# A change to a kernel

A Trainium2 kernel in Tile. Each change is traced through the code before it is run; then its result is given, and at the end why.

## The inputs

From the reference program:

~~~python
kernel_name = 'mk_hybrid_d1_jaxref_r8_bd9ab5'
~~~

The reference program's inputs, by name, type and shape:

~~~text
L0_attn_a_x: float32 [4, 1024, 256]
L0_attn_a_lora_start_indices: int32 [4]
L0_attn_a_Wq: float32 [256, 256]
L0_attn_a_Aq: float32 [4, 16, 256]
L0_attn_a_Bq: float32 [4, 256, 16]
L0_attn_a_Wk: float32 [256, 256]
L0_attn_a_Ak: float32 [4, 16, 256]
L0_attn_a_Bk: float32 [4, 256, 16]
L0_attn_a_Wv: float32 [256, 256]
L0_attn_a_Av: float32 [4, 16, 256]
L0_attn_a_Bv: float32 [4, 256, 16]
L0_attn_a_Wo: float32 [256, 256]
L0_attn_a_Ao: float32 [4, 16, 256]
L0_attn_a_Bo: float32 [4, 256, 16]
L0_attn_b_w_in: float32 [256, 1288]
L0_attn_b_conv_w: float32 [768, 4]
L0_attn_b_conv_b: float32 [768]
L0_attn_b_dt_bias: float32 [8]
L0_attn_b_A_log: float32 [8]
L0_attn_b_D: float32 [8]
L0_attn_b_norm_w: float32 [512]
L0_attn_b_w_out: float32 [512, 256]
L0_ffn_Wr: float32 [256, 4]
L0_ffn_br: float32 [4]
L0_ffn_Wg: float32 [4, 256, 1024]
L0_ffn_Wu: float32 [4, 256, 1024]
L0_ffn_Wd: float32 [4, 1024, 256]
~~~

## The kernel

This version passes the check below. Parts that the changes do not touch are left out, as marked.

~~~python
import math
from contextlib import ExitStack
from itertools import chain, count
import numpy as np
import concourse.bass as bass
import concourse.tile as tile
from concourse import mybir
from concourse._compat import with_exitstack
F32 = mybir.dt.float32
F32R = mybir.dt.float32r
I32 = mybir.dt.int32
AF = mybir.ActivationFunctionType
ALU = mybir.AluOpType
AX = mybir.AxisListType
P = 128
NB, SEQ, D = 4, 1024, 256
NBLK = SEQ // P
NH, DK = 16, 16
HG = NH // 4
NLORA, RANK = 4, 16
LR = NLORA * RANK
NE, DFF = 4, 1024
DIN, DST, DCONV, NMH, HD = 512, 128, 4, 8, 64
NCC = (DIN + 2 * DST) // P
EPS = 1e-5
MASKED = -1e30
TB = 512
NTOK = NB * SEQ
W_ROW = 2 * D + 2
FT = 256
NT = NTOK // FT + NE - 1
REG = NTOK + FT
OOB = 1 << 24
def bcast(ap, axis, n):
    a = ap.unsqueeze(axis)
    shape = list(a.shape)
    shape[axis] = n
    return a.to_broadcast(shape)
@with_exitstack
def hybrid_block(ctx: ExitStack, tc: tile.TileContext, t, out: bass.AP):
    nc = tc.nc
    keep = ctx.enter_context(tc.tile_pool(name="keep", bufs=1))
    psum_now = {}
    def psum_pool(name, two, one):
        pool = tc.tile_pool(name=name, bufs=1, space=bass.MemoryType.PSUM)
        psum_now.update(two=two, one=one)
        return pool
    def ps2(name):
        return psum_now["pool"].tile([P, 2, 512], F32, tag="two", name=name, bufs=psum_now["two"])
    def ps1(name):
        return psum_now["pool"].tile([P, 512], F32, tag="one", name=name, bufs=psum_now["one"])
    mats = keep.tile([P, 2, P], F32, tag="mats", name="mats")
    nc.sync.dma_start(mats, t["mats"].rearrange("m p c -> p m c"))
    ident, tri = mats[:, 0, :], mats[:, 1, :]
    ones = keep.tile([P, P], F32, tag="ones", name="ones")
    nc.vector.memset(ones, 1.0)
    wr = keep.tile([P, 2, NE], F32, tag="wr", name="wr")
    br = keep.tile([P, NE], F32, tag="br", name="br")
    nc.gpsimd.dma_start(wr, t["Wr"].rearrange("(k p) e -> p k e", p=P))
    nc.gpsimd.dma_start(br, t["br"].partition_broadcast(P))
    def counted(shape, pattern, name, base=0, by_partition=0):
        i = keep.tile([P, *shape], I32, tag=f"{name}_i", name=f"{name}_i")
        nc.gpsimd.iota(i, pattern=pattern, base=base, channel_multiplier=by_partition)
        f = keep.tile([P, *shape], F32, tag=name, name=name)
        nc.vector.tensor_copy(f, i)
        return f
# ... lines 67 to 71 left out
    token_no = keep.tile([P, NTOK // P], I32, tag="token_no", name="token_no")
    nc.gpsimd.iota(token_no, pattern=[[P, NTOK // P]], base=0, channel_multiplier=1)
    goes_on = keep.tile([P, NE, 4], F32, tag="goes_on", name="goes_on")
    nc.vector.memset(goes_on, 1.0)
    nc.vector.memset(goes_on[:, :, 0:1], 0.0)
    def evacuate(n, dst, src):
        if n % 2:
            nc.scalar.copy(dst, src)
        else:
            nc.vector.tensor_copy(dst, src)
    def rsqrt(v, name):
        n = v.shape[1]
        bits = keep.tile([P, n], I32, tag=f"rs_bits{n}", name=f"rs_bits_{name}", bufs=2)
        y = bits.bitcast(F32)
        u = keep.tile([P, n], F32, tag=f"rs_u{n}", name=f"rs_u_{name}", bufs=2)
        nc.vector.tensor_single_scalar(bits, v.bitcast(I32), 1, op=ALU.logical_shift_right)
        nc.vector.tensor_scalar(bits, bits, -1.0, float(0x5F3759DF), op0=ALU.mult, op1=ALU.add)
        for i in range(3):
            nc.vector.tensor_tensor(u, y, y, ALU.mult)
            nc.vector.scalar_tensor_tensor(u, u, -0.5, v, op0=ALU.mult, op1=ALU.mult)
            nc.vector.scalar_tensor_tensor(v if i == 2 else y, u, 1.5, y, op0=ALU.add, op1=ALU.mult)
    def silu2(dst, src, t):
        nc.scalar.activation(t, src, AF.Tanh, scale=0.5)
        nc.vector.scalar_tensor_tensor(dst, t, 1.0, src, op0=ALU.add, op1=ALU.mult)
    def layernorm(pool, xs, xln, name):
        n = xs.shape[1]
        stats = pool.tile([P, n, 6], F32, tag="ln_stats", name=f"stats_{name}", bufs=2)
        mv = pool.tile([P, n, 2], F32, tag="ln_mv", name=f"mv_{name}", bufs=2)
        rstd = pool.tile([P, n], F32, tag="ln_rstd", name=f"rstd_{name}", bufs=2)
# ... lines 101 to 105 left out
        shift = pool.tile([P, n], F32, tag="ln_shift", name=f"shift_{name}", bufs=2)
# ... lines 107 to 111 left out
    def transposed(xln, dst, name):
        for k in range(2):
            pt = ps1(f"xT_{name}_{k}")
            for i in range(4):
                nc.tensor.transpose(pt[:, i * P : (i + 1) * P], xln[:, i, k * P : (k + 1) * P], ident)
            evacuate(k, dst[:, k, :], pt)
    sorted_rows = tc.dram_tile([NE * REG, W_ROW], F32, name="sorted_rows")
    x_mid = tc.dram_tile([NTOK, D], F32, name="x_mid")
    blank = keep.tile([P, W_ROW // 2], F32, tag="blank", name="blank")
    nc.vector.memset(blank, 0.0)
    def fill():
        for r in range(0, NE * REG, 1024):
            nc.sync.dma_start(
                sorted_rows[r : r + 1024, :].rearrange("(p i) (h w) -> p (i h) w", p=P, h=2), bcast(blank, 1, 16)
            )
            yield
    def apart(write):
        tc.declare_no_dep(write.ins, group=counts["group"], reason="rows of its own")
        tc.add_to_no_dep_group(counts["group"], write.ins)
        counts["writes"].append(write.ins.name)
    def after_writes(gather):
        for written in counts["writes"]:
            tc.add_manual_dep(
                gather.ins,
                written,
                mybir.DependencyInfo(mybir.DependencyClass.Sync, mybir.DependencyReason.DATA),
                reason="its rows",
            )
    def small(shape, tag, name, dtype=F32, bufs=2):
        return keep.tile([P, *shape], dtype, tag=tag, name=f"{tag}_{name}", bufs=bufs)
    def new_rows(name):
        return rows_from["pool"].tile([P, 4, W_ROW], F32, tag="rows", name=f"rows_{name}", bufs=rows_from["bufs"])
    rows_from = {}
    counts = {}
    def reset_counts(name):
        counts.update(group=f"rows_{name}", writes=[])
        for what, tag in (("now", "count"), ("done", "done")):
            counts[what] = small([NE], tag, name)
            nc.vector.memset(counts[what], 0.0)
    def send(rows, tok0, name):
        for _ in send_parts(rows, tok0, name):
            pass
    def send_parts(rows, tok0, name):
        xln = rows[:, :, 0:D]
# ... lines 156 to 188 left out
        before, now = counts["now"], small([NE], "count", name)
# ... lines 190 to 209 left out
        slot = small([4], "slot", name)
        nc.vector.tensor_reduce(slot, place, axis=AX.X, op=ALU.add)
        slot_i = small([4], "slot_i", name, I32)
        nc.vector.tensor_copy(slot_i, slot)
        for i in range(4):
            apart(
                nc.gpsimd.indirect_dma_start(
                    out=sorted_rows,
                    out_offset=bass.IndirectOffsetOnAxis(ap=slot_i[:, i : i + 1], axis=0),
                    in_=rows[:, i, :],
                    in_offset=None,
                )
            )
    def tile_table(name, n_tiles, last):
        cnt, done = counts["now"], counts["done"]
        n_i = small([NE], "n_i", name, I32)
        n_t = small([NE], "n_t", name)
        nc.vector.tensor_single_scalar(n_t, cnt, float(FT - 1 if last else 0), op=ALU.add)
        nc.vector.tensor_copy(n_i, n_t)
        nc.vector.tensor_single_scalar(n_i, n_i, FT.bit_length() - 1, op=ALU.logical_shift_right)
        nc.vector.tensor_copy(n_t, n_i)
        nc.vector.tensor_tensor(n_t, n_t, done, ALU.subtract)
        end = small([NE], "end", name)
        nc.vector.tensor_tensor_scan(end, ones[:, 0:NE], n_t, 0.0, op0=ALU.mult, op1=ALU.add)
        first = small([NE], "first", name)
        nc.vector.tensor_tensor(first, end, n_t, ALU.subtract)
        def table(tag):
            return small([NT, NE], tag, name, bufs=1)[:, 0:n_tiles, :]
        tiles = bcast(tile_no[:, 0:n_tiles], 2, NE)
        is_in, j, part = table("is_in"), table("j"), table("part")
        nc.vector.tensor_tensor(is_in, tiles, bcast(end, 1, n_tiles), ALU.is_lt)
        nc.vector.tensor_tensor(j, tiles, bcast(first, 1, n_tiles), ALU.subtract)
        nc.vector.tensor_single_scalar(part, j, 0.0, op=ALU.is_ge)
        nc.vector.tensor_tensor(is_in, is_in, part, ALU.mult)
        nc.vector.tensor_tensor(j, j, bcast(done, 1, n_tiles), ALU.add)
        nc.vector.tensor_single_scalar(j, j, float(FT), op=ALU.mult)
        def summed(value, tag):
            r = small([NT], tag, name)[:, 0:n_tiles]
            nc.vector.tensor_tensor(part, value, is_in, ALU.mult)
            nc.vector.tensor_reduce(r, part, axis=AX.X, op=ALU.add)
            return r
        expert = summed(bcast(which, 1, n_tiles), "expert")
        left = table("left")
        nc.vector.tensor_tensor(left, bcast(cnt, 1, n_tiles), j, ALU.subtract)
        limit = summed(left, "limit")
        nc.vector.tensor_tensor(left, j, bcast(region, 1, n_tiles), ALU.add)
        nc.vector.tensor_single_scalar(left, left, 1.0, op=ALU.add)
        row = summed(left, "row")
        steer = small([2, NT], "steer", name, I32)
        nc.vector.tensor_copy(steer[:, 0, 0:n_tiles], expert)
        nc.vector.tensor_copy(steer[:, 1, 0:n_tiles], row)
        over = small([NT, FT // P], "over", name, bufs=1)[:, 0:n_tiles, :]
        nc.vector.tensor_tensor(over, in_tile[:, 0:n_tiles, :], bcast(limit, 2, FT // P), ALU.is_ge)
        nc.vector.tensor_single_scalar(over, over, float(OOB), op=ALU.mult)
        over_i = small([NT, FT // P], "over_i", name, I32)
        nc.vector.tensor_copy(over_i[:, 0:n_tiles, :], over)
        if not last:
            taken, now = small([NE], "taken", name), small([NE], "done", name)
            nc.vector.tensor_scalar(taken, first, -1.0, float(n_tiles), op0=ALU.mult, op1=ALU.add)
            nc.vector.tensor_single_scalar(taken, taken, 0.0, op=ALU.max)
            nc.vector.tensor_tensor(taken, taken, n_t, ALU.min)
            nc.vector.tensor_tensor(now, done, taken, ALU.add)
            counts["done"] = now
            return steer, None, over_i
        slots = small([NT, FT // P], "slots", name, bufs=1)[:, 0:n_tiles, :]
        slots_i = small([NT, FT // P], "slots_i", name, I32, bufs=1)
        nc.vector.tensor_tensor(slots, in_tile[:, 0:n_tiles, :], bcast(row, 2, FT // P), ALU.add)
        nc.vector.tensor_tensor(slots_i[:, 0:n_tiles, :], slots, over, ALU.add)
        left_i = small([1], "left_i", name, I32)
        nc.vector.tensor_copy(left_i, end[:, NE - 1 :])
        counts["left"] = left_i
        return steer, slots_i, over_i
    pf = ctx.enter_context(tc.tile_pool(name="ffn", bufs=1))
    ffn_bufs = dict(t_rows=2, t_xT=2, t_h=4, t_to=2)
    w_places, w_taken = [(pf, 3)] * 3, count()
    def ffn_tile(n, table, dst, name):
        steer, slots, over = table
        def mine(shape, tag, name, dtype=F32):
            return pf.tile([P, *shape], dtype, tag=tag, name=f"{tag}_{name}", bufs=ffn_bufs[tag])
        def weight(shape, which):
            pool, bufs = w_places[next(w_taken) % len(w_places)]
            return pool.tile([P, *shape], F32, tag="t_w", name=f"t_{which}_{name}", bufs=bufs)
        rows = mine([FT // P, W_ROW], "t_rows", name)
        e = nc.sync.value_load(steer[0:1, 0, n : n + 1], min_val=0, max_val=NE - 1)
        if slots is None:
            row = nc.sync.value_load(steer[0:1, 1, n : n + 1], min_val=0, max_val=NE * REG - FT)
            after_writes(nc.sync.dma_start(rows, sorted_rows[bass.ds(row, FT), :].rearrange("(i p) w -> p i w", p=P)))
        else:
            nc.gpsimd.memset(rows, 0.0)
            for i in range(FT // P):
                after_writes(
                    nc.gpsimd.indirect_dma_start(
                        out=rows[:, i, :],
                        out_offset=None,
                        in_=sorted_rows,
                        in_offset=bass.IndirectOffsetOnAxis(ap=slots[:, n, i : i + 1], axis=0),
                        bounds_check=NE * REG - 1,
                        oob_is_err=False,
                    )
                )
        w = {}
        for which in ("Wg", "Wu"):
            w[which] = weight([2, DFF], which)
            nc.sync.dma_start(
                w[which], t[which].rearrange("e d f -> (e d) f")[bass.ds(e * D, D), :].rearrange("(k p) f -> p k f", p=P)
            )
        yield
        pt = ps1(f"xT_{name}").rearrange("p (k i c) -> p k i c", k=2, i=2)
        for i in range(FT // P):
            for k in range(2):
                nc.tensor.transpose(pt[:, k, i, :], rows[:, i, k * P : (k + 1) * P], ident)
        xT = mine([2, FT], "t_xT", name)
        nc.vector.tensor_copy(xT.rearrange("p k (i c) -> p k i c", i=2), pt)
        yield
        wd = weight([DFF // P, D], "Wd")
        nc.sync.dma_start(
            wd, t["Wd"].rearrange("e f d -> (e f) d")[bass.ds(e * DFF, DFF), :].rearrange("(f p) d -> p f d", p=P)
        )
        hs = []
        for q in range(DFF // P // 2):
            gu = ps2(f"gu_{name}_{q}").rearrange("p f (w c) -> p f w c", w=2)
            for i in range(2):
                f = 2 * q + i
                for j, which in enumerate(("Wg", "Wu")):
                    for k in range(2):
                        nc.tensor.matmul(
                            gu[:, i, j, :], w[which][:, k, f * P : (f + 1) * P], xT[:, k, :], start=(k == 0), stop=(k == 1)
                        )
            h = mine([2, FT], "t_h", f"{name}_{q}")
            silu2(h, gu[:, :, 0, :], h)
            nc.vector.scalar_tensor_tensor(h, h, 0.5, gu[:, :, 1, :], op0=ALU.mult, op1=ALU.mult)
            hs.append(h)
            yield
        xo = rows[:, :, D : 2 * D]
        to = mine([FT // P], "t_to", name, I32)
        nc.gpsimd.tensor_tensor(to, rows[:, :, 2 * D + 1].bitcast(I32), over[:, n, :], ALU.add)
        for i in range(FT // P):
            y = ps1(f"y_{name}_{i}")[:, 0:D]
            for f in range(DFF // P):
                nc.tensor.matmul(
                    y,
                    hs[f // 2][:, f % 2, i * P : (i + 1) * P],
                    wd[:, f, :],
                    start=(f == 0),
                    stop=(f == DFF // P - 1),
                )
            nc.vector.scalar_tensor_tensor(
                xo[:, i, :], y, rows[:, i, 2 * D : 2 * D + 1], xo[:, i, :], op0=ALU.mult, op1=ALU.add
            )
            nc.gpsimd.indirect_dma_start(
                out=dst,
                out_offset=bass.IndirectOffsetOnAxis(ap=to[:, i : i + 1], axis=0),
                in_=xo[:, i, :],
                in_offset=None,
                bounds_check=NTOK - 1,
                oob_is_err=False,
            )
            yield
    def full_tiles(n):
        return max(0, -(-(n - NE * (FT - 1)) // FT))
    def one_by_one(n_tiles, dst, name):
        table = tile_table(name, n_tiles, last=False)
        tiles = [ffn_tile(n, table, dst, f"{name}_{n}") for n in range(n_tiles)]
        if tiles:
            next(tiles[0])
            yield
            yield
            yield
        for now, after in zip(tiles, [*tiles[1:], iter(())]):
            for q in range(1 + DFF // P // 2):
                next(now)
                if q == DFF // P // 2:
                    next(after, None)
                yield
            for _ in range(FT // P):
                next(now)
                yield
    def ffn_some(n_tiles, dst, name):
        yield from in_turn(n_tiles, tile_table(name, n_tiles, last=False), dst, name)
    def in_turn(n_tiles, table, dst, name):
        yield from in_turn_of([ffn_tile(n, table, dst, f"{name}_{n}") for n in range(n_tiles)], iter(()))
    def in_turn_of(tiles, last):
        next(tiles[0])
        yield
        next(tiles[0])
        for now, after in zip(tiles, [*tiles[1:], last]):
            for q in range(DFF // P // 2):
                yield
                next(now)
                if q == 0:
                    next(after, None)
            if after is not last:
                next(after)
            for _ in range(FT // P):
                yield
                next(now)
    def ffn_rest(n_tiles, dst, name):
        table = tile_table(name, n_tiles, last=True)
        n_sure = n_tiles - (NE - 1)
        tiles = [ffn_tile(n, table, dst, f"{name}_{n}") for n in range(n_tiles)]
        yield from in_turn_of(tiles[: n_sure], tiles[n_sure])
        engines = [mybir.EngineType.PE, mybir.EngineType.Activation, mybir.EngineType.DVE, mybir.EngineType.Pool, mybir.EngineType.SP]
        left = nc.values_load(counts["left"][0:1, 0:1], engines=engines, min_val=0, max_val=NT)
        for n in range(n_sure, n_tiles):
            with tc.If(left > n):
                for _ in tiles[n]:
                    pass
            if n + 1 < n_tiles:
                next(tiles[n + 1])
    def attention(pa):
        def loaded(shape, tag, src, engine, dtype=F32):
            w = pa.tile(shape, dtype, tag=tag, name=tag)
            engine.dma_start(w, src)
            return w
        starts_i = loaded([LR, NLORA], "starts_i", t["starts"].partition_broadcast(LR), nc.scalar, I32)
        owner = loaded([LR, 1], "owner", t["owner"], nc.scalar)
        bt_qkv = loaded([LR, HG, 3, 64], "bt_qkv", t["b_qkv"], nc.scalar)
        a_qkv = loaded([LR, 3, D], "a_qkv", t["a_qkv"], nc.scalar)
        rope = amats = bt_o = a_o = wo = None
        def load_more():
            nonlocal rope, amats, bt_o, a_o, wo
            rope = loaded([P, NBLK, 2, DK], "rope", t["rope"].rearrange("(n p) w e -> p n w e", p=P), nc.sync)
            amats = loaded([P, P], "amats", t["amats"][0], nc.sync)
            bt_o = loaded([LR, D], "bt_o", t["b_o"], nc.sync)
            a_o = loaded([LR, D], "a_o", t["a_o"], nc.sync)
            wo = loaded([P, 2, D], "wo", t["w_o"].rearrange("(k p) o -> p k o", p=P), nc.sync)
        starts = pa.tile([LR, NLORA], F32, tag="starts", name="starts")
        nc.vector.tensor_copy(starts, starts_i)
        below = pa.tile([LR, NB, NLORA], F32, tag="below", name="below")
        for b in range(NB):
            nc.vector.tensor_single_scalar(below[:, b, :], starts, float(b), op=ALU.is_le)
        ids = pa.tile([LR, NB], F32, tag="ids", name="ids")
        nc.vector.tensor_reduce(ids, below, axis=AX.X, op=ALU.add)
        nc.vector.tensor_scalar(ids, ids, -1.0, 0.0, op0=ALU.add, op1=ALU.max)
        msk = pa.tile([LR, NB], F32, tag="msk", name="msk")
        nc.vector.tensor_scalar(msk, ids, owner[:, 0:1], None, op0=ALU.is_equal)
        sels = []
        for p in range(2):
            w = pa.tile([P, P], F32, tag="sel", name=f"sel_{p}", bufs=2)
            nc.gpsimd.memset(w, 0.0)
            for a in range(2):
                nc.gpsimd.memset(w[64 * a + 32 * p : 64 * a + 32 * p + 2, :], 1.0)
            r = pa.tile([P, P], F32R, tag="sel_r", name=f"sel_r_{p}", bufs=2)
            nc.vector.tensor_copy(r, w)
            sels.append(r)
        vs = []
        for i in range(3):
            v = pa.tile([P, NBLK, 3 * (DK + 1) + 32], F32, tag=f"v{i}", name=f"v{i}")
            nc.gpsimd.memset(v, 0.0)
            nc.vector.memset(v[:, :, DK : 4 * (DK + 1) : DK + 1], 1.0)
            vs.append(v)
        mm = pa.tile([P, 4, P], F32, tag="mm", name="mm")
        nc.gpsimd.memset(mm, 0.0)
        dens = tc.dram_tile([NB * HG * 2, 4 * 512], F32, name="dens")
        def merge(b, weff):
            btm = pa.tile([LR, HG, 3, 64], F32, tag="btm", name=f"btm_{b}")
            nc.vector.tensor_scalar_mul(btm, bt_qkv, msk[:, b : b + 1])
            for k in range(2):
                pm = ps2(f"merge_{b}_{k}")
                for h in range(2):
                    for w in range(3):
                        nc.tensor.matmul(
                            pm[:, h, 0:384].rearrange("p (c w e) -> p c w e", c=2, w=3)[:, :, w, :],
                            a_qkv[:, w, k * P : (k + 1) * P],
                            btm[:, 2 * h : 2 * h + 2, w, :],
                            start=True,
                            stop=True,
                        )
                nc.vector.tensor_tensor(
                    weff[:, k, :].rearrange("p (h o) -> p h o", h=2),
                    pm[:, :, 0:384],
                    weff[:, k, :].rearrange("p (h o) -> p h o", h=2),
                    ALU.add,
                )
            return weff
        def merge_o(b):
            btmo = pa.tile([LR, D], F32, tag="btmo", name=f"btmo_{b}")
            nc.vector.tensor_scalar_mul(btmo, bt_o, msk[:, b : b + 1])
            weffo = pa.tile([P, 2, D], F32, tag="weffo", name=f"weffo_{b}")
            pm = ps1(f"mergeo_{b}").rearrange("p (k o) -> p k o", k=2)
            for k in range(2):
                nc.tensor.matmul(pm[:, k, :], a_o[:, k * P : (k + 1) * P], btmo, start=True, stop=True)
            nc.vector.tensor_tensor(weffo, pm, wo, ALU.add)
            return weffo
        class Batch:
            pass
        batches = {}
        def begin(b):
            B = batches[b] = Batch()
            B.xT = pa.tile([P, 2, SEQ], F32, tag="xT", name=f"xT_{b}")
            B.o = [pa.tile([P, SEQ], F32, tag="o", name=f"o_{b}_{k}", bufs=3) for k in range(2)]
            for g in range(2):
                other = b == 0 and g == 1
                xln = pa.tile([P, 4, D], F32, tag="pe" if other else "x", name=f"x_{b}_{g}", bufs=4 if other else 1)
                nc.sync.dma_start(xln, t["x"][b, g * TB : (g + 1) * TB].rearrange("(n p) d -> p n d", p=P))
                if g == 0:
                    weff = pa.tile([P, 2, HG * 192], F32, tag="weff", name=f"weff_{b}")
                    nc.sync.dma_start(weff, t["w_qkv"].rearrange("(k p) o -> p k o", p=P))
                if b == 0:
                    yield
                layernorm(pa, xln, xln, f"a{b}_{g}")
                if g == 0:
                    B.weff = merge(b, weff)
                yield
                transposed(xln, B.xT[:, :, g * 512 : (g + 1) * 512], f"a{b}_{g}")
                yield
        def finish(b, g):
            B = batches[b]
            rows = new_rows(f"a{b}_{g}")
            nc.sync.dma_start(
                rows[:, :, D : 2 * D], t["x"][b, g * TB : (g + 1) * TB].rearrange("(n p) d -> p n d", p=P)
            )
            if g == 0:
                B.weffo = merge_o(b)
            yield
            for bp in range(2):
                po = ps1(f"po_{b}_{g}_{bp}").rearrange("p (n o) -> p n o", n=2)
                for i in range(2):
                    tok = slice((4 * g + 2 * bp + i) * P, (4 * g + 2 * bp + i + 1) * P)
                    for k in range(2):
                        nc.tensor.matmul(po[:, i, :], B.o[k][:, tok], B.weffo[:, k, :], start=(k == 0), stop=(k == 1))
                xs = rows[:, 2 * bp : 2 * bp + 2, D : 2 * D]
                nc.vector.tensor_tensor(xs, po, xs, ALU.add)
            yield
            yield from send_parts(rows, b * SEQ + g * TB, f"a{b}_{g}")
            yield
        def one_of_two(name):
            return ps2(name)[:, 0, :]
        one_now = one_of_two
        class Heads:
            def __init__(self, n):
                self.n, self.b, self.c = n, n // HG, n % HG
                self.name = f"{self.b}_{self.c}"
                self.v = vs[n % 3]
                self.q, self.k, self.mneg, self.qtok, self.ktok = {}, {}, {}, {}, {}
                self.mx = None
            def project(self, bp, by=nc.gpsimd):
                B, name = batches[self.b], f"{self.name}_{bp}"
                blks = slice(2 * bp, 2 * bp + 2)
                pp = one_now(f"qkv_{name}").rearrange("p (n o) -> p n o", n=2)
                for i in range(2):
                    tok = slice((2 * bp + i) * P, (2 * bp + i + 1) * P)
                    for k in range(2):
                        nc.tensor.matmul(
                            pp[:, i, 0:192],
                            B.xT[:, k, tok],
                            B.weff[:, k, self.c * 192 : (self.c + 1) * 192],
                            start=(k == 0),
                            stop=(k == 1),
                        )
                nc.scalar.copy(
                    self.v[:, blks, 0 : 4 * (DK + 1)].rearrange("p n (j e) -> p n j e", j=4)[:, :, :, 0:DK],
                    pp[:, :, 128:192].rearrange("p n (j e) -> p n j e", j=4),
                )
                qk = pa.tile([P, 2, 8, DK], F32, tag="qk", name=f"qk_{name}", bufs=2)
                nc.scalar.copy(qk.rearrange("p n j e -> p n (j e)"), pp[:, :, 0:128])
                t1 = pa.tile([P, 2, 8, DK], F32, tag="rope1", name=f"rope1_{name}", bufs=2)
                t2 = pa.tile([P, 2, 8, DK], F32, tag="rope2", name=f"rope2_{name}")
                by.tensor_tensor(t1, qk, bcast(rope[:, blks, 0, :], 2, 8), ALU.mult)
                qkp = qk.rearrange("p n j (e w) -> p n j e w", w=2)
                t2p = t2.rearrange("p n j (e w) -> p n j e w", w=2)
                sinp = rope[:, blks, 1, :].rearrange("p n (e w) -> p n e w", w=2)
                for w in range(2):
                    by.tensor_tensor(
                        t2p[:, :, :, :, w], qkp[:, :, :, :, 1 - w], bcast(sinp[:, :, :, w], 2, 8), ALU.mult
                    )
                by.tensor_tensor(t1, t1, t2, ALU.add)
                tok = {}
                for which, (tag, his, los) in enumerate((("qtok", (0, 3), (1, 2)), ("ktok", (0, 2), (1, 3)))):
                    w = pa.tile([P, 2, 4, 4, DK], F32, tag=tag, name=f"{tag}_{name}", bufs=2 + 2 * which)
                    r = t1[:, :, 4 * which : 4 * which + 4, :]
                    for n in range(2):
                        wn = w[:, :, :, his[0] : his[1] + 1 : his[1] - his[0], :]
                        nc.scalar.copy(wn[:, n].bitcast(F32R), bcast(r[:, n], 2, 2))
                    for n in range(2):
                        wn = w[:, :, :, los[0] : los[1] + 1 : los[1] - los[0], :]
                        by.tensor_tensor(wn[:, n], bcast(r[:, n], 2, 2), bcast(w[:, n, :, 0, :], 2, 2), ALU.subtract)
                    tok[tag] = w
                self.qtok[bp], self.ktok[bp] = tok["qtok"], tok["ktok"]
            def turn(self, half, which, p):
                src, dst = ((self.qtok, self.q), (self.ktok, self.k))[which]
                pt = one_now(f"turn_{self.name}_{half}_{which}_{p}")
                for i in range(4):
                    nc.tensor.transpose(
                        pt[:, i * P : (i + 1) * P],
                        src[2 * half + i // 2][:, i % 2, 2 * p : 2 * p + 2].rearrange("p j w e -> p (j w e)"),
                        ident,
                    )
                tag = "qk"[which] + "s"
                dst[p, half] = pa.tile([P, 512], F32R, tag=tag, name=f"{tag}_{self.name}_{half}_{p}", bufs=8)
                nc.scalar.copy(dst[p, half], pt)
            def piece(self, u):
                if u in (2, 3, 6, 7):
                    self.project(u % 4 - 2 + u // 6 * 2)
                elif u in (4, 5):
                    self.turn(0, 0, u - 4)
                elif u in (8, 9):
                    self.turn(0, 1, u - 8)
                elif u in (12, 13):
                    for p in range(2):
                        self.turn(1, u - 12, p)
            def maxima(self, qb, h):
                if self.mx is None:
                    self.mx = pa.tile([P, NBLK, 4, 2], F32, tag="mx", name=f"mx_{self.name}", bufs=2)
                keys = (qb + 1) * P
                w = min(512, keys - 512 * h)
                for p in range(2):
                    sc = ps2(f"s1_{self.name}_{qb}_{h}_{p}")
                    for a in range(2):
# ... lines 619 to 629 left out
            def negated(self, qt):
                neg = pa.tile([P, 4, 4], F32, tag="neg", name=f"neg_{self.name}_{qt}", bufs=2)
# ... lines 632 to 644 left out
                self.mneg[qt] = pa.tile([P, 512], F32R, tag="mneg", name=f"mneg_{self.name}_{qt}", bufs=3)
                nc.vector.tensor_copy(self.mneg[qt], pt)
            def exps(self, qt, kc):
                off = max(0, kc * P - qt * 512)
                pes = []
                for p in range(2):
# ... lines 651 to 661 left out
                    pe = pa.tile([P, 2, 512], F32, tag="pe", name=f"pe_{self.name}_{qt}_{kc}_{p}", bufs=4)
# ... lines 663 to 670 left out
            def weigh(self, qt, kc, off, pes):
                nkc = 4 * (qt + 1)
                if kc == 0:
                    self.acc = psum_now["pool"].tile([P, 512], F32, tag="acc", name=f"acc_{self.name}_{qt}", bufs=1)
# ... lines 675 to 684 left out
            def divide(self, qt):
                B, name, n = batches[self.b], f"{self.name}_{qt}", 2 * self.n + qt
                cols = slice(qt * 512, (qt + 1) * 512)
                raw = pa.tile([P, 512], F32, tag="raw", name=f"raw_{name}")
                nc.vector.tensor_copy(raw, self.acc)
                den = pa.tile([P, DK], F32, tag="den", name=f"den_{name}", bufs=2)
# ... lines 691 to 701 left out
                if self.c % 2 == 0:
                    B.inv = getattr(B, "inv", {})
                    B.inv[qt] = pa.tile([P, 512], F32, tag="inv", name=f"inv_{name}", bufs=2)
# ... lines 705 to 715 left out
        def look(H, u):
            qb, h = first_pass[u]
            H.maxima(qb, h)
            if (qb, h) == (3, 0):
                H.negated(0)
            if u == len(first_pass) - 1:
                H.negated(1)
        first = begin(0)
        next(first)
        load_more()
        next(first)
        next(first)
        next(first)
        H, after = heads[0], heads[1]
        H.project(0)
        H.project(1, nc.vector)
        for _ in first:
            pass
        for which in range(2):
            for p in range(2):
# ... lines 736 to 754 left out
        late = None
        starting, sending, tiles, n_done = iter(()), iter(()), fill(), 0
        def stage(n_halves):
            nonlocal n_done
            n_tiles = full_tiles(n_halves * TB) - n_done
            n_done += n_tiles
            return one_by_one(n_tiles, x_mid, f"f1_{n_halves}")
        for n, H in enumerate(heads):
            after = heads[n + 1] if n + 1 < len(heads) else None
            then = heads[n + 2] if n + 2 < len(heads) else None
            for u, (qt, kc) in enumerate(second_pass):
# ... lines 766 to 779 left out
                if H.c == 1 and H.b + 1 < NB and u == 8:
                    starting = begin(H.b + 1)
                next(starting, None)
                next(sending, None)
                if u not in (2, 3, 6, 7):
                    next(tiles, None)
                if H.c == 0 and n and u == 9:
                    for _ in tiles:
                        pass
                    tiles = stage(2 * H.b)
        late[0].weigh(*late[1:])
        for _ in sending:
            pass
        sending = finish(NB - 1, 1)
        next(sending)
        for _ in tiles:
            pass
        last = stage(2 * NB - 1)
        next(last)
        for n_pieces in (3, 1, 2, 1, 1):
            next(sending)
            for _ in range(n_pieces):
                next(last)
        for _ in chain(sending, last):
            pass
        return n_done
    reset_counts("f1")
    rows_from.update(bufs=1)
    with tc.tile_pool(name="attn", bufs=1) as pa, psum_pool("psum_a", 3, 1) as psum_now["pool"]:
# ... lines 809 to 811 left out
    more_w = ctx.enter_context(tc.tile_pool(name="ffn_w", bufs=1))
    w_places += [(more_w, 2)] * 2
    rest = ffn_rest(NT - n_done, x_mid, "f1")
    next(rest)
    pb = ctx.enter_context(tc.tile_pool(name="phase_b", bufs=1))
    rows_from.update(pool=pb, bufs=1)
    def work(name, tag, bufs):
        return pb.tile([P, 512], F32, tag=tag, name=name, bufs=bufs)
    w_in = pb.tile([P, 2, 2 * DIN + 2 * DST + NMH], F32, tag="w_in", name="w_in")
    nc.sync.dma_start(w_in, t["w_in"].rearrange("(k p) o -> p k o", p=P))
    w_out = pb.tile([P, DIN // P, D], F32, tag="w_out", name="w_out")
    nc.sync.dma_start(w_out, t["w_out"].rearrange("(k p) o -> p k o", p=P))
    norm_w = pb.tile([P, DIN // P], F32, tag="norm_w", name="norm_w")
    conv_w = pb.tile([P, NCC, DCONV], F32, tag="conv_w", name="conv_w")
    conv_b = pb.tile([P, NCC], F32, tag="conv_b", name="conv_b")
    heads = pb.tile([P, 3, NMH], F32, tag="heads", name="heads")
# ... lines 828 to 836 left out
    a_of = pb.tile([P, 2, NMH], F32, tag="a_of", name="a_of")
# ... lines 838 to 841 left out
    own_h = pb.tile([P, NMH], F32, tag="own_h", name="own_h")
    own_n = pb.tile([P, 4], F32, tag="own_n", name="own_n")
# ... lines 844 to 847 left out
    by_l = pb.tile([P, NMH, P], F32R, tag="by_l", name="by_l")
    by_s = pb.tile([P, 4, P], F32R, tag="by_s", name="by_s")
    nc.vector.tensor_copy(by_l[64:P], bcast(own_h[64:P], 2, P))
    nc.vector.tensor_copy(by_s[0:64], bcast(own_n[0:64], 2, P))
    ident_r = pb.tile([P, P], F32R, tag="ident_r", name="ident_r")
    nc.vector.tensor_copy(ident_r, ident)
    later = pb.tile([P, P], F32, tag="gm", name="later", bufs=2)
    nc.sync.dma_start(later, t["amats"][1])
    later_r = pb.tile([P, 4, P], F32R, tag="later_r", name="later_r")
# ... lines 857 to 876 left out
    def per_head(w):
        return w.rearrange("p (h e) -> p h e", h=NMH)
    class Half:
        def __init__(self, b, g):
            self.b, self.g, self.name = b, g, f"m{b}_{g}"
            self.tok0 = b * SEQ + g * TB
            self.xc, self.zs, self.m, self.tok = [], [], {}, {}
        def load(self):
            name = self.name
            self.xs = pb.tile([P, 4, D], F32, tag="xs", name=f"xs_{name}", bufs=3)
            nc.sync.dma_start(self.xs, x_mid[self.tok0 : self.tok0 + TB, :].rearrange("(n p) d -> p n d", p=P))
            xln = pb.tile([P, 4, D], F32, tag="xln", name=f"xln_{name}")
            layernorm(pb, self.xs, xln, name)
            yield
            self.xT = pb.tile([P, 2, TB], F32, tag="xT_b", name=f"xT_{name}")
            transposed(xln, self.xT, name)
            nc.gpsimd.tensor_tensor(self.xs, self.xs, xln, ALU.add)
            yield
        def channels(self, cc):
            name = f"{self.name}_{cc}"
            if cc == 4 and self.g == 0:
                carries[self.b] = pb.tile([P, NCC, DCONV - 1], F32, tag="carry", name=f"carry_{self.b}", bufs=NB)
# ... lines 899 to 905 left out
            raw = pb.tile([P, DCONV - 1 + TB], F32, tag="xbc", name=f"raw_{name}", bufs=2)
# ... lines 907 to 921 left out
        def gate(self, i):
            pz = ps1(f"z_{self.name}_{i}")
            for k in range(2):
                nc.tensor.matmul(
                    pz, self.xT[:, k, i * P : (i + 1) * P], w_in[:, k, 0:DIN], start=(k == 0), stop=(k == 1)
                )
            z = work(f"z_{self.name}_{i}", "z", 8)
            silu2(z, pz, z)
            self.zs.append(z)
# ... lines 931 to 947 left out
        def sums(self):
            name, dt = self.name, self.dt
            a = pb.tile([P, 4, 4, NMH], F32, tag="a", name=f"a_{name}")
# ... lines 951 to 959 left out
            parts = pb.tile([P, P], F32, tag="parts", name=f"parts_{name}")
# ... lines 961 to 974 left out
        def front(self):
            yield from self.load()
            self.steps()
            yield
            for cc in (4, 5, 0, 1, 2, 3):
                self.channels(cc)
                yield
            for i in range(4):
                self.gate(i)
                yield
            self.sums()
            yield
        def decays(self, i):
# ... lines 988 to 995 left out
            m = pb.tile([P, NMH, P], F32, tag="m", name=f"m_{n}", bufs=2)
            nc.scalar.activation(m.rearrange("p (a h) l -> p a (h l)", a=2), pm, AF.Exp)
            gm = pb.tile([P, P], F32, tag="gm", name=f"gm_{n}", bufs=2)
# ... lines 999 to 1001 left out
        def tokens(self, i):
# ... lines 1003 to 1012 left out
            if self.goes_on(i):
# ... lines 1014 to 1017 left out
                bt = pb.tile([P, P], F32, tag="bt", name=f"bt_{n}", bufs=2)
# ... lines 1019 to 1021 left out
        def goes_on(self, i):
            return not (self.g == 1 and i == 3)
        def prepare(self, i):
            self.decays(i)
            self.tokens(i)
        def chunk(self, i):
# ... lines 1028 to 1037 left out
            if self.goes_on(i):
                pst = ps1(f"st_{n}")
                nc.tensor.matmul(pst, bt, xdr, start=True, stop=True)
                new = pb.tile([P, DIN], F32, tag="state", name=f"state_{n}", bufs=NB + 1)
# ... lines 1042 to 1074 left out
        def back(self):
            for i in range(4):
                self.project(i)
                yield
            yield from send_parts(self.rows, self.tok0, self.name)
            yield
        @property
        def B(self):
            return self.xc[0]
        @property
        def C(self):
            return self.xc[1]
    for _ in rest:
        pass
    reset_counts("f2")
    halves = [Half(b, g) for g in range(2) for b in range(NB)]
    for _ in halves[0].front():
        pass
    halves[0].prepare(0)
    plan = (
# ... lines 1095 to 1100 left out
    back = iter(())
    tiles, coming, n_done = iter(()), iter(()), 0
    for n, H in enumerate(halves):
        after = halves[n + 1] if n + 1 < len(halves) else None
        front = after.front() if after else iter(())
        for i in range(4):
            if i < 3:
                H.prepare(i + 1)
            for step in plan[i]:
                if step == i:
                    H.chunk(i)
                elif step == "s":
                    n_tiles = full_tiles(n * TB) - n_done
                    n_done += n_tiles
                    if n_tiles:
                        coming = ffn_some(n_tiles, y_out, f"f2_{n}")
                        next(coming)
                else:
                    next({"b": back, "f": front, "t": tiles}[step], None)
            if i == 3 and after:
                after.prepare(0)
        tiles, back = chain(tiles, coming), H.back()
        coming = iter(())
    for _ in range(8):
        next(back, None)
        next(tiles, None)
        next(tiles, None)
    for _ in tiles:
        pass
    for _ in ffn_rest(NT - n_done, y_out, "f2"):
        pass
def _constants():
    p = np.arange(P)
# ... lines 1134 to 1147 left out
def kernel(**inputs):
# ... lines 1149 to 1151 left out
    at, mb, ff = "L0_attn_a_", "L0_attn_b_", "L0_ffn_"
# ... lines 1153 to 1175 left out
    t = {
        k[3:]: nc.dram_tensor(k, v.shape, mybir.dt.from_np(v.dtype), kind="ExternalInput").ap()
        for k, v in arrays.items()
    }
    out = nc.dram_tensor("out_y", (NB, SEQ, D), F32, kind="ExternalOutput").ap()
# ... lines 1181 to 1185 left out
~~~

## The check

Each version is built for the chip and then run in the instruction-level simulator with its race detector on. The run must end, and the outputs must be finite and agree with the reference within bounds. A version can fail by a data race, a semaphore race, a deadlock, NaN or inf, wrong values, a read of memory that it has not written, or a refusal by the build. The simulator fills memory that was never written with NaN and refuses most reads of bytes that still belong to an earlier tile. Tile gives a tile its slot at its first write; tiles of one tag take their slots in the order in which the code first writes them, while other ready work may be reordered; a deadlock over slots is found when the kernel is built.

## Change 1, to the kernel above

~~~diff
--- before.py
+++ after.py
@@ -411,11 +411,15 @@
         engines = [mybir.EngineType.PE, mybir.EngineType.Activation, mybir.EngineType.DVE, mybir.EngineType.Pool, mybir.EngineType.SP]
         left = nc.values_load(counts["left"][0:1, 0:1], engines=engines, min_val=0, max_val=NT)
         for n in range(n_sure, n_tiles):
+            if n + 1 < n_tiles:
+                next(tiles[n + 1])
+            if n< n_tiles-1 or name=='f1':
+                for _ in tiles[n]:
+                    pass
+                continue
             with tc.If(left > n):
                 for _ in tiles[n]:
                     pass
-            if n + 1 < n_tiles:
-                next(tiles[n + 1])
     def attention(pa):
         def loaded(shape, tag, src, engine, dtype=F32):
             w = pa.tile(shape, dtype, tag=tag, name=tag)
~~~

### Trace

1. One hunk, in `ffn_rest`.
 - `next(tiles[n + 1])` moves from after the drain of `tiles[n]` to before it. This touches tags `t_rows` and `t_w`, the sync and gpsimd queues, and one value_load.
 - For `n< n_tiles-1 or name=='f1'`, `tiles[n]` is drained without `tc.If(left > n)`. This touches `t_xT`, `t_h`, `t_to`, PSUM tags "one" and "two", and the scatters to `dst`.
 - The `If` survives only for the last tile of "f2".

2. Trip counts. NT = 4096/256 + 3 = 19. After attention, full_tiles(7*512) = ceil((3584-1020)/256) = ceil(10.02) = 11, so "f1" has n_tiles = 8 and n_sure = 5. `in_turn_of(tiles[:5], tiles[5])` runs tile 5's first stage through `next(after, None)` at q == 0, and `if after is not last` keeps it from a second one. New loop: n=5 starts 6 and drains 5; n=6 starts 7 and drains 6; n=7 starts nothing and drains 7, under the `If` for "f2". Each generator is started once, so no stage is skipped or repeated. `plan` is left out, so the "f2" n_done is not visible; the last three tiles follow the same pattern.

3. Does a tile past the real count do harm when run unconditionally? For such n, `is_in` is 0 for all experts (n >= end), so expert, limit and row sum to 0. Expert 0 is within the bounds of `value_load`. `over` tests in_tile >= 0, true if in_tile counts rows from 0 (its defining lines are left out, its use as a row offset says so), giving 2^24. `slots` = in_tile + 0 + 2^24, above NE*REG-1 = 17407, so with `oob_is_err=False` nothing is gathered.

4. What do the rows then hold? `nc.gpsimd.memset(rows, 0.0)` wrote all of them. xT is 0, the matmuls give 0 from finite weights, tanh(0) = 0, h = 0, y = 0, and xo = 0. No NaN arises. `to` is 0 + 2^24, past NTOK-1 = 4095, so both scatters drop. A partly filled tile was handled with these same tables; an empty tile writes nothing.

5. Weight slots. By then `w_places` is five entries: three of pf (3 bufs) and two of more_w (2 bufs). The new take order is Wg5 Wu5 | Wg6 Wu6 | Wd5 | Wg7 Wu7 | Wd6 | Wd7. At Wd5 the live ones are Wg5, Wu5, Wg6, Wu6, Wd5: five consecutive takes, which modulo 5 are exactly three pf and two more_w wherever the counter stands. Wg6 reuses the slot five takes back, Wg4; Wu6 that of Wu4; Wd5 that of Wd4. All are read only by tile 4, drained earlier. At Wg7, five back is Wg5, drained; Wu7 takes Wu5's; Wd6 takes Wg6's predecessor ring position?

6. Correction of that last item, counting takes: Wg5=0, Wu5=1, Wg6=2, Wu6=3, Wd5=4, Wg7=5, Wu7=6, Wd6=7, Wd7=8. Wd6 at 7 lands in the pool of take 2, Wg6, which tile 6 still reads. Live at Wd6: Wg6(2), Wu6(3), Wg7(5), Wu7(6), Wd6(7); free is Wd5's (4). Could the pools mismatch? Let take 0 have residue r. Pool of residues 0,1,2 is pf, 3,4 is more_w. Live residues are r+2, r+3, r, r+1, r+2. With r+2 in pf and r+4 in more_w, pf would need four slots.

7. Which r occurs? Tiles 5's Wg index is the total of earlier takes: all earlier tiles take three each, in "f1" 11 + 5 = 16 tiles, 48 takes, r = 48 mod 5 = 3. Then r+2 = 0 (pf), r+4 = 2 (pf). Live: Wg6 residue 0 pf, Wu6 1 pf, Wg7 3 more_w, Wu7 4 more_w, Wd6 0 pf. That is pf three, more_w two: fits. Wd7 at residue 1 comes after tile 6 is drained.

8. "f2": before it 19 tiles took 57; 16 more give 35*3 = 105, r = 0. Live at Wd6: Wg6 2 pf, Wu6 3 more_w, Wg7 0 pf, Wu7 1 pf, Wd6 2 pf. That is four pf tiles with 3 bufs. Wd6 must wait for a pf release: Wg6, Wg7 and Wu7 are the holders. Wg6 is read by tile 6's gate matmuls, emitted after Wd6's DMA in code, but not dependent on Wd6; Wd6 is needed only by the y matmuls.

9. Is that a cycle? Wd6's load on sync waits for Wg6's last reader, the q=3 gate matmul. Those need Wg6, Wu6, xT6, `t_h` (4 bufs, tile 5's, whose y matmuls need Wd5) and PSUM, none of them Wd6. The y matmuls follow in PE order. Tile's release of Wg6 hangs on its accessors alone, so a wait resolves. Tile 7's Wd is in the `If`, residue 3, more_w: its holders Wu6 and Wd5 (residue 4) are finished. First-write order within the tag holds: Wd6 is written after Wu7 and before Wd7.

10. Other tags. `t_rows` has 2: tile n+1 takes n-1's, whose scatters precede it on gpsimd. f2's sends overwriting `sorted_rows` take data loaded from x_mid after f1's scatters, hence after f1's gathers, so losing the `If` blocks opens no race.

11. Forecast: a pass is likely. The riskiest access is f2's Wd6, short of a free pf slot; it is closed by `hs.append(h)` completing from Wg and Wu without `wd`, so Wg6 is freed first. A deadlock there is the remaining risk.

Verdict before the run: it passes the check (chance of passing: 73 in 100).

### Result

The version passed the check.

## Why change 1 passed

A near version deadlocked:

~~~text
DeadlockException: Deadlock detected!
Tile t_Wd_f2_6_19802 (needed by I-19794, BassTileConditionalBlock from kernel.py::420) is waiting for a slot of tag 't_w' of pool 'ffn' (bufs=3); all of that tag's slots are held by t_Wg_f2_6_19679, t_Wg_f2_7_19790, t_Wu_f2_7_19792.
If the tiles on a line above must be live at the same time, raise bufs= for their tag or give some of them another tag.
  line 1185, in kernel: with tile.TileContext(nc) as tc:
~~~

From that version to this one:

~~~diff
--- before.py
+++ after.py
@@ -414,5 +414,5 @@
             if n + 1 < n_tiles:
                 next(tiles[n + 1])
-            if name=='f1':
+            if n< n_tiles-1 or name=='f1':
                 for _ in tiles[n]:
                     pass
~~~

The tightest place is "f2" tile 6. The loop now takes weight slots in the order Wg5 Wu5 Wg6 Wu6 Wd5 Wg7 Wu7 Wd6, because `next(tiles[n + 1])` runs before tile 6 is drained. Before Wg5, 35 tiles have taken 105 slots, so over the five entries of `w_places` Wg6, Wg7, Wu7 and Wd6 all fall in pool `ffn`, which has three slots. Wd6 must therefore wait for Wg6.

Here `if n< n_tiles-1 or name=='f1'` drains tile 6 as ordinary instructions. Its gate matmuls need Wg6, Wu6 and xT but no Wd, so they finish, Wg6 is released and Wd6 gets the slot.

The near version had only `if name=='f1'`, so tile 6 stood inside `tc.If(left > n)`. Its message names that wait: `t_Wd_f2_6` is "needed by" a `BassTileConditionalBlock`, with the slots held by Wg6, Wg7 and Wu7. The block is scheduled as one unit, so the matmuls that would free Wg6 likely sit behind the slot it needs. The rule that a conditional block needs its slots as a unit comes from the message and the builder's behaviour.

Tile 7 keeps its `If` safely: its Wd goes to `ffn_w`, whose Wu6 and Wd5 have their readers outside the block.

On a chip. No chip run of this version is shown, and a pass in the simulator leaves that open.

The trace in hindsight. The forecast was right. Steps 8 and 9 decided it: step 8's four `ffn` tiles on three slots and its holders "Wg6, Wg7 and Wu7" are exactly those in the near version's message. Steps 9 and 11 are incomplete: `hs.append(h)` and the independence from Wd also stand in the version that deadlocked, so the deciding line is the condition that takes tile 6 out of the `If`. Step 8's count of 16 "f2" tiles rested on the left-out `plan`; the message's f2_6 and f2_7 fit it. Step 3's reading of `in_tile` also rested on left-out lines. The result settles the doubt about deadlock; for the simulator it shows no harm from the tiles drained without the `If`, but the expert counts that would tell whether any of those tiles was empty are not printed.

To carry over. When a prefetch is moved ahead of a conditional block, count the slots per tag and pool with the block taken as one unit: a slot that the block needs must not be held by a tile that is first written ahead of the block and whose last reader is inside that block.
